# A change to a kernel

A Trainium2 kernel in raw Bass. Each change is traced through the code before it is run; then its result is given, and at the end why.

## The inputs

From the reference program:

~~~python
kernel_name = 'mk_gnn_preln_d4_gnn_r32_a25cd8'
~~~

The reference program's inputs, by name, type and shape:

~~~text
x: float32 [3125, 128]
src: int32 [100000]
dst: int32 [100000]
edge_attr_50: float32 [100000, 50]
edge_type_8: int32 [100000]
edge_weight: float32 [100000]
L0_gnn_W1l: float32 [128, 256]
L0_gnn_b1: float32 [256]
L0_gnn_W1r: float32 [128, 256]
L0_gnn_gamma: float32 [256]
L0_gnn_beta: float32 [256]
L0_gnn_W2l: float32 [256, 128]
L0_gnn_b2: float32 [128]
L0_gnn_W2r: float32 [256, 128]
L1_gnn_mlp_w1: float32 [50, 128]
L1_gnn_mlp_b1: float32 [128]
L1_gnn_mlp_w2: float32 [128, 128]
L1_gnn_mlp_b2: float32 [128]
L1_gnn_lin1_w: float32 [128, 128]
L1_gnn_lin2_w: float32 [128, 128]
L1_gnn_lin2_b: float32 [128]
L1_gnn_lin_w: float32 [128, 128]
L1_gnn_lin_b: float32 [128]
L2_gnn_w1: float32 [8, 128, 128]
L2_gnn_sl1: float32 [128, 128]
L2_gnn_b1: float32 [128]
L2_gnn_w2: float32 [8, 128, 128]
L2_gnn_sl2: float32 [128, 128]
L2_gnn_b2: float32 [128]
L3_gnn_kernel: float32 [128, 128]
L3_gnn_bias: float32 [128]
L3_gnn_skip_weight: float32 [128]
~~~

## The kernel

This version passes the check below. Parts that the changes do not touch are left out, as marked.

~~~python
import concourse.bass as bass
from concourse import mybir
from contextlib import ExitStack
import numpy as np
fp32 = mybir.dt.float32
bf16 = mybir.dt.bfloat16
i32 = mybir.dt.int32
ALU = mybir.AluOpType
ACT = mybir.ActivationFunctionType
AX = mybir.AxisListType
N_NODES = 3125
N_EDGES = 100000
D = 128
H2 = 2
N_GAUSS = 50
N_REL = 8
P = 128
N_TILES = -(-N_NODES // P)
NODES = N_TILES * P
# ... lines 20 to 29 left out
WIN = 64
A_GROUPS = 76
A_TURNS = A_GROUPS // SLOTS
A_WIN = 20
# ... lines 34 to 42 left out
AGG = NODES + WIN
BANK = 512
COLS = [(c, min(BANK, NODES - c)) for c in range(0, NODES, BANK)]
QUADS = [(t, min(4, N_TILES - t)) for t in range(0, N_TILES, 4)]
# ... lines 47 to 50 left out
SELU_SCALE = 1.0507009873554805
SELU_ALPHA = 1.6732632423543772
# ... lines 53 to 58 left out
        self.sem, self.value = sem, 0
    def at(self, n):
        return self.value + n
    def passed(self, n):
        self.value += n
def build_gnn(nc, a, out):
    with ExitStack() as ctx:
        def sb(name, shape, dt=fp32):
            return ctx.enter_context(nc.sbuf_tensor(name, shape, dt))
# ... lines 68 to 77 left out
        h_cols = sb("h_cols", [P, H2, NODES])
        m_cols = sb("m_cols", [P, NODES])
        agg = sb("agg", [P, 2, AGG])
# ... lines 81 to 118 left out
        ident = sb("ident", [P, P])
        ones = sb("ones", [P, P])
        eps_t = sb("eps_t", [P, 1])
        w1lr = sb("w1lr", [P, 2, H2 * D])
# ... lines 123 to 136 left out
        stats = sb("stats", [P, N_TILES, 6])
        mean_var = sb("mean_var", [P, N_TILES, 2])
        ln_std = sb("ln_std", [P, N_TILES])
        inv_count = sb("inv_count", [P, N_TILES])
# ... lines 141 to 159 left out
        ps = [ctx.enter_context(nc.psum_tensor(f"ps{i}", [P, BANK], fp32)) for i in range(8)]
# ... lines 161 to 163 left out
        chain_v = tally("chain_v")
# ... lines 165 to 168 left out
        taken_s = tally("taken_s")
        rows_done = tally("rows_done")
        stored = tally("stored")
        stage_out = [tally(f"stage_out{i}") for i in range(3)]
        prepared = tally("prepared")
        wanted = tally("wanted")
        input_v = tally("input_v")
        m_ready = tally("m_ready")
        z_made = tally("z_made")
        capped_z = tally("capped_z")
        logs_made = tally("logs_made")
        add_made = tally("add_made")
# ... lines 181 to 214 left out
        def link(ins, t, eng):
            ins.then_inc(t.sem, 1)
            t.passed(1)
            eng.wait_ge(t.sem, t.value)
        def prepare():
            with nc.Block() as block:
                @block.sync
                def _(sp):
# ... lines 223 to 228 left out
                    for dst, src in (
                        (w1lr[:, 0, :], a["L0_gnn_W1l"]), (w1lr[:, 1, :], a["L0_gnn_W1r"]),
                        (w2lr[:, :, 0:D], a["L0_gnn_W2l"].rearrange("(c p) m -> p c m", p=P)),
                        (w2lr[:, :, D:2 * D], a["L0_gnn_W2r"].rearrange("(c p) m -> p c m", p=P)),
# ... lines 233 to 242 left out
                        (row_vecs[:, L0_B2, :], a["L0_gnn_b2"][None, :].broadcast_to([P, D])),
                        (row_vecs[:, LIN_B, :], a["L1_gnn_lin_b"][None, :].broadcast_to([P, D])),
                        (row_vecs[:, MLP_B2, :], a["L1_gnn_mlp_b2"][None, :].broadcast_to([P, D])),
# ... lines 246 to 248 left out
                    for i, name in enumerate(("L0_gnn_b1", "L0_gnn_gamma", "L0_gnn_beta")):
                        for c in range(H2):
                            sp.dma_start(bn_vec[:, i, c:c + 1], a[name][c * P:(c + 1) * P, None]).then_inc(loaded.sem, 16)
                            n += 1
                    sp.wait_ge(prepared.sem, 1)
                    sp.dma_start(min_dram[0, :].rearrange("(p j) -> p j", j=2), span[:, 0, :]).then_inc(stored.sem, 16)
                    sp.dma_start(min_dram[1, :].rearrange("(p j) -> p j", j=2), span[:, 1, :]).then_inc(stored.sem, 16)
                    sp.wait_ge(stored.sem, 32)
# ... lines 257 to 261 left out
                def _(pool):
                    link(nc.gpsimd.memset(ident[:, :], 0.0), chain_g, pool)
                    link(nc.gpsimd.affine_select(out=ident[:, :], in_=ident[:, :], compare_op=ALU.not_equal, fill=1.0,
# ... lines 265 to 275 left out
                def _(dve):
                    dve.wait_ge(dst_in.sem, 16)
                    link(nc.vector.tensor_copy(dst_groups, dst_groups_i), chain_v, dve)
                    link(nc.vector.tensor_scalar(dst_lift, dst_groups, 0.0, float(NODES), ALU.is_lt, ALU.mult), chain_v, dve)
                    link(nc.vector.tensor_tensor(dst_lift, dst_lift, dst_groups, ALU.add), chain_v, dve)
                    link(nc.vector.tensor_reduce(span[:, 0, :], dst_lift, AX.X, ALU.min), chain_v, dve)
                    nc.vector.tensor_reduce(span[:, 1, :], dst_groups, AX.X, ALU.max).then_inc(prepared.sem, 1)
# ... lines 283 to 287 left out
                    for first, to, n in ((0, 0, A_MADE), (A_GROUPS, A_MADE, B_MADE)):
                        edges = slice(first * GROUP, (first + n) * GROUP)
                        into = slice(to * GROUP, (to + n) * GROUP)
# ... lines 291 to 293 left out
                        link(nc.vector.tensor_copy(a_src_part[:, into], temp_i), chain_v, dve)
                        link(nc.vector.tensor_scalar(temp_i, src_idx[:, edges], P.bit_length() - 1, None, ALU.arith_shift_right), chain_v, dve)
                        link(nc.vector.tensor_copy(a_src_tile[:, into], temp_i), chain_v, dve)
# ... lines 297 to 308 left out
                    nc.vector.tensor_reduce(span_max[:, 0:1], span_row, AX.X, ALU.max)
                    ab = A_GROUPS + B_GROUPS
                    nc.vector.tensor_reduce(span_max[:, 1:2], span_row[:, 0:A_GROUPS], AX.X, ALU.max)
                    nc.vector.tensor_reduce(span_max[:, 2:3], base_row[:, 0:A_GROUPS], AX.X, ALU.max)
                    nc.vector.tensor_reduce(span_max[:, 3:4], span_row[:, A_GROUPS:ab], AX.X, ALU.max)
                    nc.vector.tensor_reduce(span_max[:, 4:5], base_row[:, A_GROUPS:ab], AX.X, ALU.max)
                    link(nc.vector.tensor_reduce(span_max[:, 5:6], base_row[:, A_GROUPS:ab], AX.X, ALU.min), chain_v, dve)
# ... lines 316 to 319 left out
                    for k, (bound, is_so) in enumerate(((float(WIN), ALU.is_lt), (float(A_WIN), ALU.is_lt), (last_a, ALU.is_le),
# ... lines 321 to 323 left out
                    for k in range(1, 6):
                        link(nc.vector.tensor_tensor(fits[:, k:k + 1], fits[:, k:k + 1], fits[:, k - 1:k], ALU.mult), chain_v, dve)
                    for first, to, n, fit in ((0, 0, A_GROUPS, 2), (A_GROUPS, A_MADE, B_GROUPS, 5)):
                        temp = a_temp[:, 0:n * GROUP]
                        link(nc.vector.tensor_scalar(temp, dst_rel[:, first * GROUP:(first + n) * GROUP], 1.0, fits[:, fit:fit + 1],
                                                     ALU.add, ALU.mult), chain_v, dve)
                        link(nc.vector.tensor_scalar(a_dst_rel[:, to * GROUP:(to + n) * GROUP], temp, -1.0, None, ALU.add), chain_v, dve)
# ... lines 331 to 337 left out
                    link(nc.vector.tensor_scalar(turns_f[:, 0:1], a_fit, float(A_TURNS), None, ALU.mult), chain_v, dve)
                    link(nc.vector.scalar_tensor_tensor(turns_f[:, 2:3], b_fit, float(B_TURNS), turns_f[:, 0:1], ALU.mult, ALU.add), chain_v, dve)
                    for k, less in ((0, A_TAIL), (2, 0)):
                        link(nc.vector.tensor_scalar(turns_f[:, k + 1:k + 2], turns_f[:, k:k + 1], -1.0, float(TURNS - less),
                                                     ALU.mult, ALU.add), chain_v, dve)
# ... lines 343 to 345 left out
            for t, n in ((dst_in, 16), (edges_in, 48), (prepared, 1), (wanted, 1), (stored, 32), (stage_out[0], 32)):
                t.passed(n)
        def node_phase(front=None, residual=None, norm=True, weight=None, layer=None, h_table=False, to_out=False,
                       clear=False, clear_first=False, clear_adjacency=False):
            n_quads = len(QUADS)
            lag = 2 if not norm else 5 if layer is not None else 3
            steps = n_quads + lag + 1
            stage = h_rows[:, :, :].rearrange("p t f -> p (t f)")
            rel_stage = m_cols[:, :]
            if layer is not None and residual is not None:
                rel_stage = h_cols[:, 1, :]
            half = N_REL * D // 2
            ADD, TURNED, PROD = (ps[1], ps[2]), ps[3], ps[4:8]
            full_tiles = N_NODES // P
            def quad(q):
                t, n = QUADS[q]
                return t, n, slice(t * P, (t + n) * P)
            def in_range(q):
                return 0 <= q < n_quads
            with nc.Block() as block:
                @block.tensor
                def _(pe):
                    def tail(q):
                        t, n, _ = quad(q)
                        pe.wait_ge(cols_ready.sem, cols_ready.at(q + 1))
                        if weight is not None:
                            if q >= 4:
                                pe.wait_ge(taken_s.sem, taken_s.at(q - 3))
                            for i in range(n):
                                last = nc.tensor.matmul(PROD[q % 4][:, i * P:(i + 1) * P], h_cols[:, 0, (t + i) * P:(t + i + 1) * P],
                                                        weight, start=True, stop=True)
                            last.then_inc(made_t.sem, 1)
                        if layer is not None:
                            for u in range(t, t + n):
                                if u >= 2:
                                    pe.wait_ge(taken_v.sem, taken_v.at(u - 1))
                                    pe.wait_ge(taken_s.sem, taken_s.at(u - 1))
                                for part in range(2):
                                    last = nc.tensor.matmul(PROD[2 * (u % 2) + part][:, :], h_cols[:, 0, u * P:(u + 1) * P],
                                                            rel_w[:, layer, part * half:(part + 1) * half], start=True, stop=True)
                                last.then_inc(made_t.sem, 1)
                    if front == "softplus":
                        for q in range(n_quads):
                            t, n, cols = quad(q)
                            if q >= 4:
                                pe.wait_ge(m_ready.sem, m_ready.at(q - 3))
                            nc.tensor.matmul(PROD[q % 4][:, 0:n * P], sq_w[:, LIN2, :], agg[:, 0, cols], start=True, stop=True
                                             ).then_inc(z_made.sem, 1)
                    for step in range(steps):
                        q = step
                        if residual is not None and in_range(q):
                            t, n, cols = quad(q)
                            if front != "mean":
                                pe.wait_ge(m_ready.sem, m_ready.at(q + 1))
                            if q >= 2:
                                pe.wait_ge(x_ready.sem, x_ready.at(q - 1))
                            for i in range(n):
                                m = (agg[:, 0, :] if front == "mean" else m_cols)[:, (t + i) * P:(t + i + 1) * P]
                                into = ADD[q % 2][:, i * P:(i + 1) * P]
                                if residual is ident:
                                    last = nc.tensor.transpose(into, m, ident[:, :])
                                else:
                                    last = nc.tensor.matmul(into, m, residual, start=True, stop=True)
                            last.then_inc(add_made.sem, 1)
                        if in_range(q - lag) and (weight is not None or layer is not None):
                            if front == "softplus" and q == lag:
                                pe.wait_ge(m_ready.sem, m_ready.at(n_quads))
                            tail(q - lag)
                        if norm and in_range(q - 2):
                            t, n, cols = quad(q - 2)
# ... lines 416 to 418 left out
                            for i in range(n):
                                last = nc.tensor.transpose(TURNED[:, i * P:(i + 1) * P], h_rows[:, t + i, :], ident[:, :])
                            last.then_inc(turned.sem, 1)
                @block.scalar
                def _(act):
                    nc.scalar.preload_act_table_set("natural_log_exp_and_others")
                    def tail(q):
                        t, n, cols = quad(q)
                        if weight is not None:
                            act.wait_ge(made_t.sem, made_t.at(q + 1))
                            nc.scalar.copy(stage[:, cols], PROD[q % 4][:, 0:n * P]).then_inc(taken_s.sem, 1)
                        if layer is not None:
                            for u in range(t, t + n):
# ... lines 432 to 434 left out
                                o = (u % 3) * N_REL * D + half
                                nc.scalar.copy(rel_stage[:, o:o + half], PROD[2 * (u % 2) + 1][:, :]).then_inc(taken_s.sem, 1)
                    def exponential(q):
                        t, n, cols = quad(q)
                        act.wait_ge(capped_z.sem, capped_z.at(q + 1))
                        nc.scalar.activation(m_cols[:, cols], m_cols[:, cols], ACT.Exp).then_inc(prepared.sem, 1)
                    if front == "softplus":
                        for q in range(n_quads):
                            t, n, cols = quad(q)
                            exponential(q)
                            act.wait_ge(prepared.sem, prepared.at(q + 1))
                            nc.scalar.activation(m_cols[:, cols], m_cols[:, cols], ACT.Ln, bias=ones[:, 0:1]).then_inc(logs_made.sem, 1)
                    for step in range(steps):
                        q = step - 1
                        if front == "selu" and in_range(step):
                            exponential(step)
                        if norm and in_range(q):
                            t, n, cols = quad(q)
# ... lines 453 to 457 left out
                        if norm and in_range(q - 1):
                            t, n, cols = quad(q - 1)
# ... lines 460 to 462 left out
                                                            scale=ln_scale[:, u:u + 1])
                            last.then_inc(rows_done.sem, 1)
                        if in_range(q + 1 - lag) and (weight is not None or layer is not None):
                            tail(q + 1 - lag)
                @block.vector
                def _(dve):
                    def tail(q):
                        t, n, cols = quad(q)
                        for u in range(t, t + n):
                            if u >= 3:
                                dve.wait_ge(stage_out[u % 3].sem, stage_out[u % 3].at(16 * (u // 3)))
                            dve.wait_ge(made_t.sem, made_t.at(u + 1))
                            o = (u % 3) * N_REL * D
                            nc.vector.tensor_copy(rel_stage[:, o:o + half], PROD[2 * (u % 2)][:, :]).then_inc(taken_v.sem, 1)
                    if front == "softplus":
                        for step in range(n_quads + 1):
                            if step < n_quads:
                                t, n, cols = quad(step)
                                dve.wait_ge(z_made.sem, z_made.at(step + 1))
                                nc.vector.tensor_scalar(m_cols[:, cols], PROD[step % 4][:, 0:n * P], vecs[:, LIN2_B:LIN2_B + 1], EXP_CAP,
                                                        ALU.add, ALU.min).then_inc(capped_z.sem, 1)
                            if step:
                                t, n, cols = quad(step - 1)
                                dve.wait_ge(logs_made.sem, logs_made.at(step))
# ... lines 487 to 493 stand in the diff
                            if front == "relu":
                                if norm:
                                    nc.vector.tensor_scalar(into, src, 0.0, None, ALU.max).then_inc(m_ready.sem, 1)
                                else:
                                    nc.vector.tensor_scalar(h_cols[:, 0, cols], src, 0.0, None, ALU.max).then_inc(cols_ready.sem, 1)
# ... lines 499 to 504 stand in the diff
                                dve.wait_ge(add_made.sem, add_made.at(q + 1))
                                xs = x_rows[:, t:t + n, :].rearrange("p t f -> p (t f)")
                                if front == "mean":
                                    for i in range(n):
                                        last = nc.vector.scalar_tensor_tensor(x_rows[:, t + i, :], ADD[q % 2][:, i * P:(i + 1) * P],
                                                                              inv_count[:, t + i:t + i + 1], x_rows[:, t + i, :],
                                                                              ALU.mult, ALU.add)
                                else:
                                    last = nc.vector.tensor_tensor(xs, xs, ADD[q % 2][:, 0:n * P], ALU.add)
                                if norm:
                                    last.then_inc(chain_v.sem, 1)
                                    dve.wait_ge(chain_v.sem, chain_v.at(2 * q + 1))
                                else:
                                    last.then_inc(x_ready.sem, 1)
                            if norm:
                                for u in range(t, t + n):
                                    last = nc.vector.bn_stats(stats[:, u, :], x_rows[:, u, :])
                                last.then_inc(chain_v.sem, 1)
                                dve.wait_ge(chain_v.sem, chain_v.at((2 if residual is not None else 1) * (q + 1)))
                                for u in range(t, t + n):
                                    last = nc.vector.bn_aggr(mean_var[:, u, :], stats[:, u, :])
                                last.then_inc(x_ready.sem, 1)
                        if norm and in_range(q - 1):
                            t, n, cols = quad(q - 1)
                            dve.wait_ge(scale_ready.sem, scale_ready.at(q))
                            nc.vector.scalar_tensor_tensor(ln_shift[:, t:t + n], mean_var[:, t:t + n, 0], -1.0, ln_scale[:, t:t + n],
                                                           ALU.mult, ALU.mult).then_inc(shift_ready.sem, 1)
                        if norm and in_range(q - 2):
# ... lines 533 to 547 stand in the diff
                def _(pool):
                    if clear_first:
                        nc.gpsimd.memset(agg[:, :, :], 0.0)
                    if clear_adjacency:
                        nc.gpsimd.memset(adj_mem[:, :], 0.0)
                    if clear:
                        pool.wait_ge(add_made.sem, add_made.at(n_quads))
                        nc.gpsimd.memset(agg[:, 0, :], 0.0)
                @block.sync
                def _(sp):
                    rows_out = table.rearrange("(t p) f -> p t f", p=P)
                    if h_table or weight is not None:
                        for q0, q1 in ((0, 3), (3, 6), (6, 7)):
                            t0, t1 = QUADS[q0][0], QUADS[q1 - 1][0] + QUADS[q1 - 1][1]
                            if h_table:
                                sp.wait_ge(rows_done.sem, rows_done.at(q1))
                            else:
                                sp.wait_ge(taken_s.sem, taken_s.at(q1))
                            sp.dma_start(rows_out[:, t0:t1, :], h_rows[:, t0:t1, :]).then_inc(stored.sem, 16)
                        sp.wait_ge(stored.sem, stored.at(48))
                    if layer is not None:
                        for t in range(N_TILES):
                            sp.wait_ge(taken_v.sem, taken_v.at(t + 1))
                            sp.wait_ge(taken_s.sem, taken_s.at(t + 1))
                            o = (t % 3) * N_REL * D
                            sp.dma_start(rel_table[t * P * N_REL:(t + 1) * P * N_REL, :].rearrange("(p r) f -> p (r f)", r=N_REL),
                                         rel_stage[:, o:o + N_REL * D]).then_inc(stage_out[t % 3].sem, 16)
                        for i in range(3):
                            sp.wait_ge(stage_out[i].sem, stage_out[i].at(16 * len(range(i, N_TILES, 3))))
                    if to_out:
                        for q in range(n_quads):
                            t, n, _ = quad(q)
                            sp.wait_ge(x_ready.sem, x_ready.at(q + 1))
                            full = min(t + n, full_tiles) - t
                            if full:
                                sp.dma_start(out[t * P:(t + full) * P, :].rearrange("(t p) f -> p t f", p=P),
                                             x_rows[:, t:t + full, :]).then_inc(stored.sem, 16)
                            else:
                                sp.dma_start(out[t * P:N_NODES, :], x_rows[0:N_NODES - t * P, t, :]).then_inc(stored.sem, 16)
                        sp.wait_ge(stored.sem, stored.at(16 * n_quads))
            def count(t, n):
                if n:
                    t.passed(n)
            count(m_ready, n_quads if front in ("softplus", "selu") or (front == "relu" and norm) else 0)
            count(z_made, n_quads if front == "softplus" else 0)
            count(capped_z, n_quads if front in ("softplus", "selu") else 0)
            count(prepared, n_quads if front in ("softplus", "selu") else 0)
            count(logs_made, {"softplus": 1, "selu": 2}.get(front, 0) * n_quads)
            count(add_made, n_quads if residual is not None else 0)
            count(x_ready, n_quads if norm or residual is not None else 0)
            count(chain_v, ((2 if residual is not None else 1) * n_quads) if norm else 0)
            for t in (chain_s, scale_ready, shift_ready, rows_done, turned):
                count(t, n_quads if norm else 0)
            count(cols_ready, n_quads if norm or layer is not None else 0)
            count(made_t, n_quads if weight is not None else N_TILES if layer is not None else 0)
            count(taken_s, n_quads if weight is not None else N_TILES if layer is not None else 0)
            count(taken_v, N_TILES if layer is not None else 0)
            count(stored, 48 if h_table or weight is not None else 16 * n_quads if to_out else 0)
            if layer is not None:
                for i in range(3):
                    stage_out[i].passed(16 * len(range(i, N_TILES, 3)))
        def sage_hidden():
            n_quads = len(QUADS)
            before = h_rows[:, :, :].rearrange("p t f -> p (t f)"), h_cols[:, 1, :]
            pieces = [(c, min(BANK, N_NODES - c)) for c in range(0, N_NODES, BANK)]
# ... lines 613 to 621 stand in the diff
                        if q >= 2:
# ... lines 623 to 628 stand in the diff
                        cols = slice(t * P, (t + n) * P)
# ... lines 630 to 640 stand in the diff
                        pe.wait_ge(cols_ready.sem, cols_ready.at(H2 * (q + 1)))
                        if q >= 4:
                            pe.wait_ge(taken_v.sem, taken_v.at(q - 3))
                        for i in range(n):
                            for f in range(H2):
                                last = nc.tensor.matmul(ps[q % 4][:, i * P:(i + 1) * P], h_cols[:, f, (t + i) * P:(t + i + 1) * P],
                                                        w2lr[:, f, 0:D], start=(f == 0), stop=(f == H2 - 1))
                        last.then_inc(turned.sem, 1)
                @block.scalar
                def _(act):
                    nc.scalar.preload_act_table_set("natural_log_exp_and_others")
                    for q, (t, n) in enumerate(QUADS):
# ... lines 653 to 659 stand in the diff
                    act.wait_ge(chain_s.sem, chain_s.at(1))
                    nc.scalar.activation(ln_std[:, 0:H2], ln_std[:, 0:H2], ACT.Exp, scale=-0.5).then_inc(scale_ready.sem, 1)
                    act.wait_ge(shift_ready.sem, shift_ready.at(1))
                    for q, (t, n) in enumerate(QUADS):
                        cols = slice(t * P, (t + n) * P)
                        for f in range(H2):
                            nc.scalar.activation(h_cols[:, f, cols], before[f][:, cols], ACT.Relu, bias=ln_shift[:, f:f + 1],
                                                 scale=ln_scale[:, f:f + 1]).then_inc(cols_ready.sem, 1)
                @block.vector
                def _(dve):
                    def means(q):
                        t, n = QUADS[q]
                        cols = slice(t * P, (t + n) * P)
# ... lines 673 to 693 stand in the diff
                                                 .rearrange("p s k -> p (s k)"))
                    last.then_inc(x_ready.sem, 1)
                    dve.wait_ge(scale_ready.sem, scale_ready.at(1))
                    link(nc.vector.tensor_tensor(ln_scale[:, 0:H2], ln_std[:, 0:H2], bn_vec[:, 1, :], ALU.mult), chain_v, dve)
                    link(nc.vector.tensor_tensor(ln_shift[:, 0:H2], mean_var[:, 0:H2, 0], ln_scale[:, 0:H2], ALU.mult), chain_v, dve)
                    nc.vector.tensor_tensor(ln_shift[:, 0:H2], bn_vec[:, 2, :], ln_shift[:, 0:H2], ALU.subtract).then_inc(shift_ready.sem, 1)
                    for q, (t, n) in enumerate(QUADS):
                        cols = slice(t * P, (t + n) * P)
                        dve.wait_ge(turned.sem, turned.at(q + 1))
                        nc.vector.tensor_copy(before[0][:, cols], ps[q % 4][:, 0:n * P]).then_inc(taken_v.sem, 1)
                @block.gpsimd
                def _(pool):
                    pool.wait_ge(m_ready.sem, m_ready.at(n_quads))
                    nc.gpsimd.memset(agg[:, 0, :], 0.0)
                @block.sync
                def _(sp):
                    rows_out = table.rearrange("(t p) f -> p t f", p=P)
                    for q0, q1 in ((0, 3), (3, 6), (6, 7)):
                        t0, t1 = QUADS[q0][0], QUADS[q1 - 1][0] + QUADS[q1 - 1][1]
                        sp.wait_ge(taken_v.sem, taken_v.at(q1))
                        sp.dma_start(rows_out[:, t0:t1, :], h_rows[:, t0:t1, :]).then_inc(stored.sem, 16)
# ... lines 715 to 721 stand in the diff
            link(nc.vector.tensor_scalar(cyc_round, cyc, 12582912.0, None, ALU.add), chain_v, dve)
            link(nc.vector.tensor_scalar(cyc_round, cyc_round, 12582912.0, None, ALU.subtract), chain_v, dve)
            nc.vector.tensor_tensor(cyc, cyc, cyc_round, ALU.subtract).then_inc(input_v.sem, 1)
            dve.wait_ge(edges_in.sem, edges_in.at(16))
            link(nc.vector.tensor_scalar(rel_idx[:, :], src_idx[:, :], float(N_REL), None, ALU.mult), chain_v, dve)
            link(nc.vector.tensor_tensor(rel_idx[:, :], rel_idx[:, :], type_i, ALU.add), chain_v, dve)
            rest = e_weight[:, 0:(A_GROUPS + B_MADE) * GROUP]
            for k in range(3):
                link(nc.vector.tensor_copy(a_weight_b[:, :], rest), chain_v, dve)
                link(nc.vector.tensor_copy(a_weight[:, k, :], a_weight_b[:, :]), chain_v, dve)
                if k < 2:
                    temp = a_temp[:, 0:(A_GROUPS + B_MADE) * GROUP]
                    link(nc.vector.tensor_tensor(temp, rest, a_weight[:, k, :], ALU.subtract), chain_v, dve)
                    rest = temp
            dve.wait_ge(taken_s.sem, taken_s.at(1))
            link(nc.vector.tensor_tensor(cyc, cyc, cyc, ALU.mult), chain_v, dve)
            link(nc.vector.tensor_scalar(e_cut[:, :], cyc, -1.0, 1.0, ALU.mult, ALU.add), chain_v, dve)
            dve.wait_ge(made_t.sem, made_t.at(len(QUADS) + 1))
            link(nc.vector.scalar_tensor_tensor(row_vecs[:, MLP_B2, :], ps[7][:, 0:D], -LN2, row_vecs[:, MLP_B2, :],
                                                ALU.mult, ALU.add), chain_v, dve)
            link(nc.vector.scalar_tensor_tensor(row_vecs[:, LIN_B, :], ps[7][:, D:2 * D], -LN2, row_vecs[:, LIN_B, :],
                                                ALU.mult, ALU.add), chain_v, dve)
            rest = row_vecs[:, MLP_B2, :]
            for k in range(3):
# ... lines 746 to 750 left out
            link(nc.vector.tensor_scalar(b2_left[:, 0, :], b2_parts[:, 0, :], ident[:, 0:1], None, ALU.mult), chain_v, dve)
            for k in (1, 2):
                link(nc.vector.scalar_tensor_tensor(b2_left[:, k % 2, :], b2_parts[:, k, :], ident[:, k:k + 1],
                                                    b2_left[:, (k - 1) % 2, :], ALU.mult, ALU.add), chain_v, dve)
# ... lines 755 to 757 left out
        def aside_scalar(act):
            act.wait_ge(input_v.sem, input_v.at(1))
            nc.scalar.activation(cyc, cyc, ACT.Sin, scale=float(np.pi)).then_inc(taken_s.sem, 1)
        def aside_tensor(pe):
            pe.wait_ge(taken_v.sem, taken_v.at(len(QUADS)))
            nc.tensor.matmul(ps[7][:, 0:D], ones[:, :], sq_w[:, MLP2, :], start=True, stop=True)
            nc.tensor.matmul(ps[7][:, D:2 * D], ones[:, :], sq_w[:, LIN, :], start=True, stop=True).then_inc(made_t.sem, 1)
# ... lines 765 to 769 left out
        def edge_round(source, indices, weights=None, counts=False, filters=False, add_rows=None, start=None, residual=False,
                       by_adjacency=0, build=None, sections=((None, True, None),), save_adjacency=False, load_before=None):
            r, before = rounds[0], spared[0]
# ... lines 773 to 776 left out
            SUMS, W_BANK, Z_BANK = (ps[0], ps[1]), (ps[2], ps[3]), ps[4:8]
            ADJ, A_COUNTS, PRODUCT = (ps[2], ps[3]), (ps[4], ps[5]), (ps[4], ps[5])
# ... lines 779 to 789 left out
            def turns_of(eng):
                left = eng.value_load(turns_i[0:1, 1:2], min_val=TURNS - A_TURNS - A_TAIL, max_val=TURNS - A_TAIL) + A_TAIL
                done = left * (SLOTS * before) + (r - before) * N_GROUPS
# ... lines 793 to 815 left out
            with nc.Block() as block:
# ... lines 817 to 827 left out
                if filters:
                    @block.sync
                    def _(sp):
                        cols = a["attr_cols"]
                        for s in range(SLOTS):
                            sp.dma_start(attr[:, s, :], cols[:, s * G_EDGES:(s + 1) * G_EDGES]).then_inc(attr_in[s].sem, 16)
                        with sp.Fori(1, ATTR_TURNS) as turn:
                            for s in range(SLOTS):
                                sp.wait_ge(z_ready.sem, turn * SLOTS + (s + 1 - SLOTS))
                                sp.dma_start(attr[:, s, :], cols[:, bass.ds(turn * (SLOTS * G_EDGES) + s * G_EDGES, G_EDGES)]
# ... lines 838 to 841 left out
                def _(pe):
                    more = more_windows(pe)
                    skip, left, done = turns_of(pe)
                    if start:
                        for q, (t, n) in enumerate(QUADS):
                            if q >= 2:
                                pe.wait_ge(taken_s.sem, taken_s.at(q - 1))
                            nc.tensor.matmul(ps[6 + q % 2][:, 0:n * P], start[0], h_cols[:, 0, t * P:(t + n) * P], start=True, stop=True
                                             ).then_inc(made_t.sem, 1)
                    if residual:
                        for q, (t, n) in enumerate(QUADS):
                            if q >= 2:
                                pe.wait_ge(taken_v.sem, taken_v.at(q - 1))
                            for i in range(n):
                                for f in range(H2):
                                    last = nc.tensor.matmul(ps[6 + q % 2][:, i * P:(i + 1) * P], h_cols[:, f, (t + i) * P:(t + i + 1) * P],
                                                            w2lr[:, f, D:2 * D], start=(f == 0), stop=(f == H2 - 1))
# ... lines 859 to 863 left out
                    def second_layer(slot, filt_count):
                        pe.wait_ge(filt_ready.sem, filt_count)
                        for j in range(GROUP):
                            wj = W_BANK[slot % 2][:, j * D:(j + 1) * D]
# ... lines 868 to 870 left out
                    def sums(s, hot, hot_for_counts, into, done):
                        for j in range(GROUP):
                            last = nc.tensor.matmul(into[:, 0:WIN], rows[:, s, j, :], hot[:, j, :], start=(j == 0), stop=(j == GROUP - 1))
                        if counts:
                            for j in range(GROUP):
                                last = nc.tensor.matmul(into[:, WIN:2 * WIN], hot_for_counts[0][:, :], hot_for_counts[1][:, j, :],
# ... lines 877 to 892 left out
                    def join_pairs(turn, m):
# ... lines 894 to 896 left out
                        for j in range(GROUP):
                            pairs = pair_hot[m % 2][:, j, :, :].rearrange("p t w -> p (t w)")
                            for k in range(3 if kind else 1):
                                part = weight_hot[m][:, k, j, :] if kind else part_hot[m % 2][:, j, :]
                                last = nc.tensor.matmul(ADJ[m % 2][:, 0:N_TILES * A_WIN], part, pairs, start=(j == 0 and k == 0),
# ... lines 902 to 907 left out
                    def product(k, which):
                        if k >= 2:
                            pe.wait_ge(product_added.sem, product_added.at(k - 1))
                        for t in range(N_TILES):
                            last = nc.tensor.matmul(PRODUCT[k % 2][:, 0:half], h_rows[:, t, :], adj[:, t, which * half:(which + 1) * half],
                                                    start=(t == 0), stop=(t == N_TILES - 1))
# ... lines 914 to 969 left out
                if start:
                    @block.scalar
                    def _(act):
                        for q, (t, n) in enumerate(QUADS):
                            act.wait_ge(made_t.sem, made_t.at(q + 1))
                            nc.scalar.activation(agg[:, 0, t * P:(t + n) * P], ps[6 + q % 2][:, 0:n * P], ACT.Identity,
                                                 bias=start[1], scale=start[2]).then_inc(taken_s.sem, 1)
                        if save_adjacency:
                            act.wait_ge(adj_saved.sem, 16)
                            nc.scalar.copy(adj_mem[:, :], zero_t[:, :].broadcast_to([P, N_TILES * A_COLS])).then_inc(adj_cleared.sem, 1)
# ... lines 980 to 1005 left out
                def _(dve):
# ... lines 1007 to 1014 left out
                    if residual:
                        for q, (t, n) in enumerate(QUADS):
                            dve.wait_ge(made_t.sem, made_t.at(q + 1))
                            xs = x_rows[:, t:t + n, :].rearrange("p t f -> p (t f)")
                            nc.vector.tensor_tensor(xs, xs, ps[6 + q % 2][:, 0:n * P], ALU.add).then_inc(taken_v.sem, 1)
# ... lines 1020 to 1031 left out
                    def cap(slot, count, first=False):
# ... lines 1033 to 1035 left out
                        nc.vector.tensor_scalar(soft[:, slot % 2, :], Z_BANK[slot][:, :], vecs[:, MLP_B1:MLP_B1 + 1], EXP_CAP,
                                                ALU.add, ALU.min).then_inc(z_capped.sem, 1)
                    def softplus(slot, count):
                        dve.wait_ge(ln_ready.sem, count)
                        nc.vector.scalar_tensor_tensor(filt[:, slot, :], Z_BANK[slot][:, :], vecs[:, MLP_B1:MLP_B1 + 1],
                                                       soft[:, slot % 2, :], ALU.add, ALU.max).then_inc(filt_ready.sem, 1)
                    def weigh(turn, s):
# ... lines 1043 to 1045 left out
                        nc.vector.tensor_tensor(msg, msg, W_BANK[s % 2][:, :], ALU.mult).then_inc(weighed.sem, 1)
                    def next_one_hots(turn, at_turn, s):
                        one_hots(onehot[:, s % 2, :, :], iota_f[:, 0:WIN], dst_rel, at_turn * SLOTS + s).then_inc(onehot_ready.sem, 1)
                    def add_sums(turn, at_turn, s, putting=False):
# ... lines 1050 to 1054 left out
                        into = agg[:, 0:planes, bass.ds(column, WIN)]
                        nc.vector.tensor_tensor(into, into, sum_of(SUMS[s % 2]), ALU.add).then_inc(summed.sem, 1)
                        with dve.If(more > 0):
# ... lines 1058 to 1061 left out
                            with dve.Fori(0, more) as w:
# ... lines 1063 to 1069 left out
                                into = agg[:, 0:planes, bass.ds(column, WIN)]
                                nc.vector.tensor_tensor(into, into, sum_of(SUMS[s % 2]), ALU.add).then_inc(more_summed.sem, 1)
# ... lines 1072 to 1093 left out
                    def add_pairs(turn, m):
# ... lines 1095 to 1097 left out
                        into = adj[:, :, bass.ds(column, A_WIN)]
                        nc.vector.tensor_tensor(into, into, ADJ[m % 2][:, 0:N_TILES * A_WIN].rearrange("p (t w) -> p t w", w=A_WIN), ALU.add
                                                ).then_inc(a_added.sem, 1)
                        if counts:
                            dve.wait_ge(summed.sem, turn * SLOTS + done + (m + 3))
                            into = agg[:, 1, bass.ds(column, A_WIN)]
                            nc.vector.tensor_tensor(into, into, A_COUNTS[m % 2][:, 0:A_WIN], ALU.add).then_inc(a_added.sem, 1)
                    def add_product(k, which, first):
                        dve.wait_ge(product_made.sem, product_made.at(k + 1))
                        into = agg[:, 0, first + which * half:first + (which + 1) * half]
                        nc.vector.tensor_tensor(into, into, PRODUCT[k % 2][:, 0:half], ALU.add).then_inc(product_added.sem, 1)
# ... lines 1109 to 1122 left out
                    if start:
                        dve.wait_ge(taken_s.sem, taken_s.at(len(QUADS)))
# ... lines 1125 to 1191 left out
        node_phase(front="mean", residual=ident, weight=sq_w[:, LIN1, :], clear=True)
        edge_round(table, src_idx, weights=e_cut, filters=True, add_rows=LIN_B)
        node_phase(front="softplus", residual=sq_w[:, LIN, :], layer=0, clear_adjacency=True)
        edge_round(rel_table, rel_idx, start=(sq_w[:, SL1, :], vecs[:, R_B1:R_B1 + 1], 1.0), build=(1, 2, 0))
        node_phase(front="relu", norm=False, layer=1)
        edge_round(rel_table, rel_idx, start=(sq_w[:, SL2, :], vecs[:, R_B2:R_B2 + 1], 1.0), build=(1, 1, A_MADE),
                   save_adjacency=True, sections=((B_HEAD, False, None), (None, True, None)))
        node_phase(front="relu", residual=ident, weight=sq_w[:, KER, :])
# ... lines 1200 to 1202 left out
        node_phase(front="selu", residual=ident, norm=False, to_out=True)
# ... lines 1204 to 1235 left out
~~~

## The check

Each version is built for the chip and then run in the instruction-level simulator with its race detector on. The run must end, and the outputs must be finite and agree with the reference within bounds. A version can fail by a data race, a semaphore race, a deadlock, NaN or inf, wrong values, a read of memory that it has not written, or a refusal by the build. The simulator fills memory that was never written with NaN and refuses most reads of bytes that still belong to an earlier tile. The race detector takes semaphore waits and drains, with what follows from them, as order. Queue order serves between TensorE's matmuls and transposes, except in the row-tile case below; on another engine it does not order a compute instruction's write after an earlier compute instruction's read, whatever the distance. It also counts as data races, when nothing orders them, two engines on one PSUM bank and 32-partition quadrant, reads included; two matmuls from different row tiles of one tiling mode into one bank and quadrant; and two Pool instructions in which different Q7 cores both read or both write the same 16 partitions, the cores being counted from each operand's start partition. A wait on an engine's compute instruction covers its earlier compute instructions. Most reads of SBUF or PSUM bytes last written under another tensor's name are refused, padding included.

## Change 1, to the kernel above

~~~diff
--- before.py
+++ after.py
@@ -487,7 +487,7 @@
                                 nc.vector.scalar_tensor_tensor(m_cols[:, cols], PROD[(step - 1) % 4][:, 0:n * P], vecs[:, LIN2_B:LIN2_B + 1],
                                                                m_cols[:, cols], ALU.add, ALU.max).then_inc(m_ready.sem, 1)
                     for step in range(steps):
-                        q = step - 1
+                        q = step - (2 if front == "selu" else 1)
                         if in_range(step):
                             t, n, cols = quad(step)
                             src, into = agg[:, 0, cols], m_cols[:, cols]
@@ -499,6 +499,14 @@
                             if front == "selu":
                                 nc.vector.tensor_scalar(into, src, 0.0, None, ALU.min).then_inc(capped_z.sem, 1)
                                 nc.vector.tensor_scalar(src, src, 0.0, SELU_SCALE, ALU.max, ALU.mult).then_inc(logs_made.sem, 1)
+                        if front == "selu" and in_range(step - 1):
+                            t, n, cols = quad(step - 1)
+                            into = m_cols[:, cols]
+                            dve.wait_ge(prepared.sem, prepared.at(step))
+                            nc.vector.tensor_scalar(into, into, SELU_SCALE * SELU_ALPHA, -SELU_SCALE * SELU_ALPHA,
+                                                    ALU.mult, ALU.add).then_inc(logs_made.sem, 1)
+                            dve.wait_ge(logs_made.sem, logs_made.at(min(2 * step + 1, 2 * n_quads)))
+                            nc.vector.tensor_tensor(into, into, agg[:, 0, cols], ALU.add).then_inc(m_ready.sem, 1)
                         if in_range(q):
                             t, n, cols = quad(q)
                             if residual is not None:
@@ -533,15 +541,6 @@
                             t, n, cols = quad(q - 2)
                             dve.wait_ge(turned.sem, turned.at(q - 1))
                             nc.vector.tensor_copy(h_cols[:, 0, cols], TURNED[:, 0:n * P]).then_inc(cols_ready.sem, 1)
-                        if in_range(step):
-                            t, n, cols = quad(step)
-                            into = m_cols[:, cols]
-                            if front == "selu":
-                                dve.wait_ge(prepared.sem, prepared.at(step + 1))
-                                nc.vector.tensor_scalar(into, into, SELU_SCALE * SELU_ALPHA, -SELU_SCALE * SELU_ALPHA,
-                                                        ALU.mult, ALU.add).then_inc(logs_made.sem, 1)
-                                dve.wait_ge(logs_made.sem, logs_made.at(2 * (step + 1)))
-                                nc.vector.tensor_tensor(into, into, agg[:, 0, cols], ALU.add).then_inc(m_ready.sem, 1)
                         if layer is not None and in_range(q + 1 - lag):
                             tail(q + 1 - lag)
                 @block.gpsimd
@@ -613,9 +612,11 @@
             with nc.Block() as block:
                 @block.tensor
                 def _(pe):
-                    for t in range(N_TILES):
-                        last = nc.tensor.matmul(ps[7][:, t:t + 1], agg[:, 1, t * P:(t + 1) * P], ident[:, 0:1], start=True, stop=True)
-                    last.then_inc(add_made.sem, 1)
+                    def node_counts(q):
+                        t, n = QUADS[q]
+                        for u in range(t, t + n):
+                            last = nc.tensor.matmul(ps[5][:, u:u + 1], agg[:, 1, u * P:(u + 1) * P], ident[:, 0:1], start=True, stop=True)
+                        last.then_inc(add_made.sem, 1)
                     def inverses(q):
                         t, n = QUADS[q]
                         pe.wait_ge(capped_z.sem, capped_z.at(q + 1))
@@ -623,6 +624,8 @@
                             pe.wait_ge(m_ready.sem, m_ready.at(q - 1))
                         nc.tensor.matmul(ps[6 + q % 2][:, 0:n * P], ones[:, :], h_cols[:, 1, t * P:(t + n) * P], start=True, stop=True
                                          ).then_inc(z_made.sem, 1)
+                    for q in range(4):
+                        node_counts(q)
                     inverses(0)
                     inverses(1)
                     for q, (t, n) in enumerate(QUADS):
@@ -630,11 +633,13 @@
                         pe.wait_ge(m_ready.sem, m_ready.at(q + 1))
                         for f in range(H2):
                             k = q * H2 + f
-                            if k >= 6:
-                                pe.wait_ge(taken_s.sem, taken_s.at(k - 5))
-                            nc.tensor.matmul(ps[k % 6][:, 0:n * P], w1lr[:, 0, f * D:(f + 1) * D], m_cols[:, cols], start=True, stop=False)
-                            nc.tensor.matmul(ps[k % 6][:, 0:n * P], w1lr[:, 1, f * D:(f + 1) * D], h_cols[:, 0, cols],
+                            if k >= 5:
+                                pe.wait_ge(taken_s.sem, taken_s.at(k - 4))
+                            nc.tensor.matmul(ps[k % 5][:, 0:n * P], w1lr[:, 0, f * D:(f + 1) * D], m_cols[:, cols], start=True, stop=False)
+                            nc.tensor.matmul(ps[k % 5][:, 0:n * P], w1lr[:, 1, f * D:(f + 1) * D], h_cols[:, 0, cols],
                                              start=False, stop=True).then_inc(made_t.sem, 1)
+                        if q + 4 < n_quads:
+                            node_counts(q + 4)
                         if q + 2 < n_quads:
                             inverses(q + 2)
                     for q, (t, n) in enumerate(QUADS):
@@ -653,7 +658,7 @@
                         for f in range(H2):
                             k = q * H2 + f
                             act.wait_ge(made_t.sem, made_t.at(k + 1))
-                            nc.scalar.activation(before[f][:, t * P:(t + n) * P], ps[k % 6][:, 0:n * P], ACT.Identity,
+                            nc.scalar.activation(before[f][:, t * P:(t + n) * P], ps[k % 5][:, 0:n * P], ACT.Identity,
                                                  bias=bn_vec[:, 0, f:f + 1]).then_inc(taken_s.sem, 1)
                     act.wait_ge(x_ready.sem, x_ready.at(1))
                     nc.scalar.activation(ln_std[:, 0:H2], mean_var[:, 0:H2, 1], ACT.Ln, bias=eps_t[:, :]).then_inc(chain_s.sem, 1)
@@ -673,21 +678,27 @@
                         dve.wait_ge(z_made.sem, z_made.at(q + 1))
                         nc.vector.tensor_tensor(m_cols[:, cols], agg[:, 0, cols], ps[6 + q % 2][:, 0:n * P], ALU.mult
                                                 ).then_inc(m_ready.sem, 1)
-                    dve.wait_ge(add_made.sem, add_made.at(1))
-                    link(nc.vector.tensor_scalar(inv_count[:, :], ps[7][:, 0:N_TILES], 1.0, None, ALU.max), chain_v, dve)
-                    link(nc.vector.reciprocal(inv_count[:, :], inv_count[:, :]), chain_v, dve)
+                    def half_stats(i):
+                        c, n = pieces[i]
+                        for f in range(H2):
+                            dve.wait_ge(taken_s.sem, taken_s.at(i * H2 + f + 1))
+                            last = nc.vector.bn_stats(stats[:, f * len(pieces) + i, :], before[f][:, c:c + n])
+                        return last
                     for q, (t, n) in enumerate(QUADS):
+                        dve.wait_ge(add_made.sem, add_made.at(q + 1))
+                        link(nc.vector.tensor_scalar(inv_count[:, t:t + n], ps[5][:, t:t + n], 1.0, None, ALU.max), chain_v, dve)
+                        link(nc.vector.reciprocal(inv_count[:, t:t + n], inv_count[:, t:t + n]), chain_v, dve)
                         eye = ident[:, :].rearrange("p (o c) -> p o c", o=1).broadcast_to([P, n, P])
                         inv = inv_count[:, t:t + n].rearrange("p (t o) -> p t o", o=1).broadcast_to([P, n, P])
                         nc.vector.tensor_tensor(h_cols[:, 1, t * P:(t + n) * P].rearrange("p (t c) -> p t c", c=P), eye, inv, ALU.mult
                                                 ).then_inc(capped_z.sem, 1)
                         if q >= 1:
                             means(q - 1)
+                        if q >= 4:
+                            half_stats(q - 4)
                     means(n_quads - 1)
-                    for i, (c, n) in enumerate(pieces):
-                        for f in range(H2):
-                            dve.wait_ge(taken_s.sem, taken_s.at(i * H2 + f + 1))
-                            last = nc.vector.bn_stats(stats[:, f * len(pieces) + i, :], before[f][:, c:c + n])
+                    for i in range(n_quads - 4, n_quads):
+                        last = half_stats(i)
                     link(last, chain_v, dve)
                     for f in range(H2):
                         last = nc.vector.bn_aggr(mean_var[:, f, :], stats[:, f * len(pieces):(f + 1) * len(pieces), :]
@@ -715,7 +726,7 @@
                     sp.wait_ge(stored.sem, stored.at(48))
             for t, n in ((m_ready, n_quads), (made_t, H2 * n_quads), (taken_s, H2 * n_quads), (cols_ready, H2 * n_quads),
                          (turned, n_quads), (taken_v, n_quads), (chain_s, 1), (x_ready, 1), (scale_ready, 1), (shift_ready, 1),
-                         (stored, 48), (z_made, n_quads), (capped_z, n_quads), (add_made, 1)):
+                         (stored, 48), (z_made, n_quads), (capped_z, n_quads), (add_made, n_quads)):
                 t.passed(n)
         def aside_vector(dve):
             link(nc.vector.tensor_scalar(cyc, e_weight[:, :], 1.0 / 20.0, None, ALU.mult), chain_v, dve)
~~~

### Trace

**Step 1. The hunks.**
- H1 (`node_phase`, VectorE): `q = step - 2` for selu; moves the residual add (`add_made`, `ADD[q % 2]`, `x_ready`) one step later.
- H2: the selu finish for quad `step - 1` is placed after the front of quad `step`; touches `prepared`, `logs_made`, `m_ready`, `m_cols`, `agg[:, 0]`.
- H3: the old selu finish is removed, with its waits on `prepared` and `logs_made`.
- H4 (`sage_hidden`, TensorE): the count matmuls become `node_counts(q)`, move from `ps[7]` to `ps[5]`, and increment `add_made` once per quad.
- H5: `node_counts(0..3)` are issued before `inverses(0)`.
- H6: the ring `k % 6` becomes `k % 5`, the wait becomes `taken_s.at(k - 4)`, and `node_counts(q + 4)` is added inside the loop.
- H7: ScalarE reads `ps[k % 5]`.
- H8 (VectorE): per-quad `add_made` wait, read of `ps[5][:, t:t + n]`, per-quad reciprocal; `half_stats` is interleaved.
- H9: the `add_made` tally becomes `n_quads`.

**Step 2. Numbers.** `N_TILES` = 25, `n_quads` = 7, QUADS = (0,4), (4,4) … (20,4), (24,1). `pieces` has 7 entries, the last (3072, 53). Each `ps[i]` is [128, 512] fp32, one 2 KiB bank.

**Step 3. Selu counts (H1 to H3).** The call has `norm=False`, so `lag` = 2 and `steps` = 10. `logs_made` increments on VectorE in this order: step 0 max(0) gives 1; step 1 max(1) gives 2, scale(0) gives 3; step 3 max(3) gives 6, scale(2) gives 7; step 6 gives 12 and 13; step 7 has no front, and scale(6) gives 14.
The waits `min(2 * step + 1, 14)` are 3, 7, 13 and 14. Each equals the value just after the scale, and 14 matches the tally `2 * n_quads`.
Does the scale see the exponential? `prepared.at(step)` is the Exp of quad `step - 1`, which itself waited on `capped_z.at(q + 1)`. The final add reads `agg[:, 0, cols]` written by max(step − 1), an earlier VectorE instruction that the `logs_made` wait covers.

**Step 4. Selu residual.** At step s VectorE gives `m_ready` s, then waits on `add_made.at(s - 1)` for q = s − 2. TensorE makes that add after `m_ready.at(q + 1)` = s − 1, given in step s − 1, and `x_ready.at(q - 1)`, given in step s − 2. No cycle forms. q = 6 falls at step 8, inside the 10 steps. `ADD[q % 2]` is rewritten only after `x_ready.at(q - 1)`, the read of quad q − 2. Other fronts keep `q = step - 1`, and the removed block acted only for selu.

**Step 5. `ps[5]`, first trips.** TensorE issues, with no wait between them:
- `node_counts(0)`: columns 0–3, `add_made` 1
- `node_counts(1)`: columns 4–7, `add_made` 2
- `node_counts(2)`: columns 8–11, `add_made` 3
- `node_counts(3)`: columns 12–15, `add_made` 4

Each matmul has a [128, 128] stationary operand, so it writes all 128 partitions, all four quadrants. TensorE's first wait after these is `capped_z.at(1)` in `inverses(0)`.
VectorE at q = 0 runs `dve.wait_ge(add_made.sem, add_made.at(q + 1))`, value 1, then reads `ps[5][:, 0:4]` on all partitions.
Is this read ordered against the writes of columns 4–15? The wait covers `node_counts(0)` and what precedes it. The twelve later matmuls come after that increment, so the read is not after them. `node_counts` has no wait on any VectorE semaphore, so they are not after the read.
The columns are disjoint, but the bank and quadrants are the same. The Trainium skill, "PSUM — Partial Sum Buffer", states that two engines on one bank and quadrant collide even at disjoint columns, and that the guard must be by bank and quadrant, not by address. The check counts this as a data race. The removed code had one increment after all 25 matmuls, so its single read followed every write.

**Step 6. `ps[5]`, later trips.** `node_counts(4)` (columns 16–19) comes in loop trip q = 0 after `m_ready.at(1)`. That increment is `means(0)`, issued in VectorE trip 1 after its read of columns 4–7. So the reads of trips 0 and 1 precede this write.
The read of trip 2 (columns 8–11) waits on `add_made.at(3)` only and comes after `means(0)`. It is unordered against `node_counts(4)`.
Likewise `node_counts(5)` follows `m_ready.at(2)` and meets the read of trip 3, and `node_counts(6)` (column 24) follows `m_ready.at(3)` and meets the read of trip 4. Trip 1's read also meets `node_counts(2)` and `(3)`. Only the last trips are clean: trip 6 waits for value 7, after every write.
On values: `start=True` clears written-bits and not data, and nothing accumulates here, so earlier columns keep their counts.

**Step 7. The ring of five.** k runs 0–13. k = 5 writes `ps[0]` after `taken_s.at(1)`, ScalarE's read of k = 0. k = 9 writes `ps[4]` after `at(5)`, the read of k = 4. k = 13 writes `ps[3]` after `at(9)`, the read of k = 8. The ring no longer touches `ps[5]`.
The second TensorE loop writes `ps[q % 4]` after `cols_ready`, which ScalarE increments after all its Identity reads.

**Step 8. Deadlock?** VectorE trip 4 waits on `add_made.at(5)`. TensorE gives it in trip 0 after `m_ready.at(1)`, from VectorE trip 1. Trip 6 needs value 7 from TensorE trip 2, which needs `m_ready.at(3)` from `means(2)` in VectorE trip 3, and `taken_s.at(1)` for k = 5.
`means(2)` needs `z_made.at(3)`: `inverses(2)` in TensorE trip 0 waits on `capped_z.at(3)` and `m_ready.at(1)`, both given earlier.
`half_stats(0)` in trip 4 waits on `taken_s` 1 and 2, from TensorE trip 0; `half_stats(2)` waits on 5 and 6, from trip 2. Every wait points backwards. Seven `add_made` increments match H9.

**Step 9. `half_stats` and `inv_count`.** `half_stats` runs for i = 0, 1, 2 in the loop and `range(3, 7)` after it, so all seven pieces are covered, filling `stats` rows 0–13. `link(last, ...)` covers the earlier `bn_stats` before `bn_aggr`.
`before[1]` is `h_cols[:, 1, :]`. VectorE's later `eye * inv` writes go to quads 5 and 6, while the reads of pieces 0–2 concern other columns, already rewritten by ScalarE under the `taken_s` wait.
The `inv_count` slices are written, linked, inverted and linked before the multiply reads them. The head of `inverses` and `means` is unchanged. What earlier phases did with `ps[5]` lies in lines left out.

**Step 10. Weighing.** The selu reordering, the ring, the tallies and the statistics close on their waits. The fault left is the sharing of bank `ps[5]`: VectorE's read of columns 0–3 after `add_made.at(1)` has no order against `node_counts(1..3)`, and later trips repeat the pattern. The missing order is structural, since no wait links the two on any schedule. `sage_hidden` feeds `inv_count` to the `front="mean"` phase, so it runs before the selu phase. The forecast is a data race, a PSUM bank conflict between TensorE and VectorE on `ps[5]`.

Verdict before the run: it fails with a data race (chance of passing: 4 in 100).

### Result

The version failed with a data race.

~~~text
PsumBankConflict: PSUM bank conflict (core 0): DVE READ(ps5) and the earlier PE WRITE(ps5) both use PSUM bank 5, partitions 0-31, and nothing orders them: the earlier instruction is PE instruction #1672 and engine DVE is only synchronized with PE instructions through #1663.
Prior Instruction I-2506 :  PE Matmult out=[dt.float32@ps5_set+12:[[512, 128], [1, 1]]] in=[dt.float32@ident_set:[[128, 128], [1, 1]], dt.float32@agg_set+4800:[[6528, 128], [1, 128]]] start_tensor_calc=True stop_tensor_calc=True tile_size=(128, 128) tile_position=(0, 0) 
Current Instruction I-2695 : DVE TensorScalarPtr wait:S[add_made]>=1 out=[dt.float32@inv_count_set:[[25, 128], [1, 4]]] in=[dt.float32@ps5_set:[[512, 128], [1, 4]], 1] op0=AluOpType.max reverse0=False op1=AluOpType.bypass reverse1=False apply_transpose=False is_tensor_scalar_addr=False is_scalar_tensor_tensor=False is_tensor_tensor_scan=False negate_second_output=False  update:S[chain_v]++1
~~~

## Trying a fix

Step 5 found this. PE #1672 writes ps5 column 12 (I-2506, from node_counts(3)); DVE I-2695 reads columns 0–3 after `add_made` 1, which covers PE only through #1663, column 3. A repair must place each node_counts(q + 1) after inverses(q), whose `capped_z` wait follows read q.

~~~diff
--- before.py
+++ after.py
@@ -625,8 +625,9 @@
                         nc.tensor.matmul(ps[6 + q % 2][:, 0:n * P], ones[:, :], h_cols[:, 1, t * P:(t + n) * P], start=True, stop=True
                                          ).then_inc(z_made.sem, 1)
-                    for q in range(4):
-                        node_counts(q)
+                    node_counts(0)
                     inverses(0)
+                    node_counts(1)
                     inverses(1)
+                    node_counts(2)
                     for q, (t, n) in enumerate(QUADS):
                         cols = slice(t * P, (t + n) * P)
@@ -639,8 +640,8 @@
                             nc.tensor.matmul(ps[k % 5][:, 0:n * P], w1lr[:, 1, f * D:(f + 1) * D], h_cols[:, 0, cols],
                                              start=False, stop=True).then_inc(made_t.sem, 1)
-                        if q + 4 < n_quads:
-                            node_counts(q + 4)
                         if q + 2 < n_quads:
                             inverses(q + 2)
+                        if q + 3 < n_quads:
+                            node_counts(q + 3)
                     for q, (t, n) in enumerate(QUADS):
                         pe.wait_ge(cols_ready.sem, cols_ready.at(H2 * (q + 1)))
~~~

Read q of `ps[5]` now follows the writes through node_counts(q) and precedes node_counts(q + 1), by way of `capped_z.at(q + 1)`. The new risk is a deadlock: VectorE trip q + 3 needs counts issued at the end of TensorE trip q, behind inverses(q + 2), which needs only VectorE trip q + 2. That wait points backwards, and `add_made` still totals seven. A pass is likely; the selu reordering has not yet been reached by the run. Chance of passing: 90 in 100.

The patched version passed the check.

The run confirms that the new order removes the conflict without a deadlock; the patched version was not run on a chip. The patch cures the fault and gives up the four early count groups. "must place" is too strong: alternating two count banks beside a ring of four, with each node_counts(q + 2) after inverses(q), would also serve, not run. "has not yet been reached by the run" rests on left-out calls.

## Why change 1 failed

The rule stands in the Trainium skill, "PSUM — Partial Sum Buffer": two engines need an order per bank and quadrant, not per address. In the original kernel one increment followed all 25 matmuls, so the single read came after every write.

On a chip, by that page, an overlap in time raises `PSUM_COLLISION` and can return wrong data to the reader (not run).

The trace in hindsight. Step 5 decided it, with the right cause.

Step 6 is false in "Only the last trips are clean": only trip 6 is. Trip 5 waits for value 6, and its earlier waits (`z_made.at(4)`, `taken_s.at(2)`) do not cover `node_counts(6)`.

The later conflicts of step 6 have the same cause and were not reported by the run; none is left in the patched version. That version keeps the selu reordering, the ring of five and `half_stats`, which supports steps 3, 4, 7 and 9 in the simulator only. Step 8 describes the failing schedule, and the patched version issues the counts in another order. Step 10 inferred the phase order; the call of `sage_hidden` is left out.

To carry over. When one increment after a run of matmuls is split into several so that a reader can start early, check each read against every later matmul into the same PSUM bank and quadrant; disjoint columns do not separate them.
